# A change to a kernel

A Trainium2 kernel in raw Bass. Each change is traced through the code before it is run; then its result is given, and at the end why.

## The inputs

From the reference program:

~~~python
kernel_name = 'mk_gps_d2_gnn_r32_1842f0'
~~~

The reference program's inputs, by name, type and shape:

~~~text
x: float32 [625, 1024]
src: int32 [10625]
dst: int32 [10625]
edge_weight: float32 [10625]
L0_gnn_W: float32 [1024, 1024]
L0_mix_gamma1: float32 [1024]
L0_mix_beta1: float32 [1024]
L0_mix_wq: float32 [1024, 16, 64]
L0_mix_wk: float32 [1024, 16, 64]
L0_mix_wv: float32 [1024, 16, 64]
L0_mix_wo: float32 [16, 64, 1024]
L0_mix_w1: float32 [1024, 128]
L0_mix_b1: float32 [128]
L0_mix_w2: float32 [128, 1024]
L0_mix_b2: float32 [1024]
L0_ffn_gate_w: float32 [1024, 8]
L0_ffn_gate_up_w: float32 [8, 1024, 128]
L0_ffn_down_w: float32 [8, 64, 1024]
L1_gnn_rms_w: float32 [1024]
L1_gnn_W_down: float32 [1024, 256]
L1_gnn_Wl: float32 [256, 256]
L1_gnn_Wr: float32 [256, 256]
L1_gnn_att: float32 [4, 64]
L1_gnn_W_up: float32 [256, 1024]
L1_mix_Wq: float32 [1024, 1024]
L1_mix_Wk: float32 [1024, 1024]
L1_mix_Wv: float32 [1024, 1024]
L1_mix_Wo: float32 [1024, 1024]
L1_mix_bo: float32 [1024]
L1_mix_proj: float32 [266, 64]
L1_ffn_gate_w: float32 [16, 1024]
L1_ffn_We1: float32 [16, 511, 1024]
L1_ffn_be1: float32 [16, 511]
L1_ffn_We3: float32 [16, 511, 1024]
L1_ffn_be3: float32 [16, 511]
L1_ffn_We2: float32 [16, 1023, 512]
L1_ffn_be2: float32 [16, 1023]
L1_ffn_Ws1: float32 [1023, 1024]
L1_ffn_bs1: float32 [1023]
L1_ffn_Ws3: float32 [1023, 1024]
L1_ffn_bs3: float32 [1023]
L1_ffn_Ws2: float32 [1023, 1024]
L1_ffn_bs2: float32 [1023]
~~~

## The kernel

This version passes the check below. Parts that the changes do not touch are left out, as marked.

~~~python
from contextlib import ExitStack
import concourse.bass as bass
from concourse import mybir
F32 = mybir.dt.float32
BF16 = mybir.dt.bfloat16
F32R = mybir.dt.float32r
F16 = mybir.dt.float16
I32 = mybir.dt.int32
ACT = mybir.ActivationFunctionType
ALU = mybir.AluOpType
AX = mybir.AxisListType
P = 128
N = 625
T = 5
R = N // T
D = 1024
K = D // P
HALF = 512
HEADS, DH = 16, 64
EB = 85
EDGES = EB * R
M = 266
GH, GD = 4, 64
HID = GH * GD
NE0, FF0 = 8, 64
NE1, INTER = 16, 512
SLOTS_W = 6
# ... lines 28 to 34 left out
        self.sem, self.n = sem, 0
    def mark(self, ins, by=1):
        ins.then_inc(self.sem, by)
        self.n += by
        return self.n
# ... lines 40 to 48 left out
        self.sum = sb(name + "_sum", [R, T], scope=scope)
        self.pick = sb(name + "_pick", [R, T], scope=scope)
        self.rank = sb(name + "_rank", [R, ne], scope=scope)
class Ring:
    def __init__(self, banks, filled, emptied):
        self.banks, self.filled, self.emptied = banks, filled, emptied
        self.made = self.taken = 0
    def produce(self, pe):
        if self.made >= len(self.banks):
            pe.wait_ge(self.emptied, self.made - len(self.banks) + 1)
        self.made += 1
        return self.banks[(self.made - 1) % len(self.banks)]
    def consume(self, eng):
        self.taken += 1
        eng.wait_ge(self.filled, self.taken)
        return self.banks[(self.taken - 1) % len(self.banks)]
    def wait_empty(self, eng):
        if self.made:
            eng.wait_ge(self.emptied, self.made)
class Weights:
    def __init__(self, ring, loaded):
        self.ring, self.loaded = ring, loaded
# ... lines 71 to 73 left out
    def issue(self, sp, until=None):
        while self.issued < (len(self.sources) if until is None else until):
# ... lines 76 to 82 left out
            sp.dma_start(self.ring[:, slot, 0:src.shape[1]], src).then_inc(self.loaded[slot], 16)
            self.issued += 1
    def free(self, sem, value):
        self.freed.append((sem, value))
# ... lines 87 to 91 left out
def tok(t):
    return slice(t * R, (t + 1) * R)
def gps_kernel(nc, a, out):
    ctx = ExitStack()
    with ctx:
        def sem(name):
            return ctx.enter_context(nc.semaphore(name))
        def sb(name, shape, dt=F32, scope=ctx):
            return scope.enter_context(nc.sbuf_tensor(name, shape, dt))
# ... lines 101 to 112 left out
        ident = sb("ident", [P, P])
# ... lines 114 to 122 left out
        banks = [ctx.enter_context(nc.psum_tensor(f"bank{i}", [P, HALF], F32)) for i in range(8)]
        d_filled, d_emptied = sem("d_filled"), sem("d_emptied")
        s_filled, s_emptied = sem("s_filled"), sem("s_emptied")
        dring = Ring(banks[0:4], d_filled, d_emptied)
        sring = Ring(banks[4:8], s_filled, s_emptied)
        wt = Weights(wring, [sem(f"weights_in_{i}") for i in range(SLOTS_W)])
# ... lines 129 to 131 left out
        pool_step = Steps(sem("pool_step"))
# ... lines 133 to 137 left out
        wt.sources = (
            [a["L0_W"][i] for i in range(2)] + [a["L0_wq"][i] for i in range(2)]
            + [a["L0_wk"][i] for i in range(2)] + [a["L0_wv"][i] for i in range(2)]
            + [a["L0_wo"][i] for i in range(2)] + [a["L0_mlp"]]
            + [a["L0_gate_up"][i] for i in range(2)] + [a["L0_down"]]
            + [a["L1_gnn_in"]]
# ... lines 144 to 149 left out
        wt.slot_of = ([n % SLOTS_W for n in range(MIX_LOADS)] + [n % 3 for n in range(MIX_LOADS, FFN_LOADS)]
                      + [3, 4, 5])
        ln_calls = [0]
        def after(eng, steps):
            eng.wait_ge(steps.sem, steps.n)
# ... lines 155 to 194 left out
        def pe_transposes(pe, src, chunks=K):
            for k in range(chunks):
                ring = (dring, sring)[k % 2]
                bank = ring.produce(pe)
                for t in range(4):
                    ins = pe.transpose(bank[:, tok(t)], src[:, t, k * P:(k + 1) * P], ident[0:R, 0:R])
                ins.then_inc(ring.filled, 1)
            for g in range(chunks // 4):
                ring = (dring, sring)[g % 2]
                bank = ring.produce(pe)
                for j in range(4):
                    k = 4 * g + j
                    ins = pe.transpose(bank[:, tok(j)], src[:, 4, k * P:(k + 1) * P], ident[0:R, 0:R])
                ins.then_inc(ring.filled, 1)
        def evac_transposes(eng, ring, parity, dst, put, chunks=K, scaled=False):
            for k in range(parity, chunks, 2):
                bank = ring.consume(eng)
                put(dst[:, k, 0:4 * R], bank[:, 0:4 * R], k).then_inc(ring.emptied, 1)
            for g in range(parity, chunks // 4, 2):
                bank = ring.consume(eng)
                if not scaled:
                    put(dst[:, 4 * g:4 * g + 4, 4 * R:N],
                        bank[:, 0:4 * R].rearrange("p (k r) -> p k r", k=4), 4 * g)\
                        .then_inc(ring.emptied, 1)
                else:
                    for j in range(4):
                        ins = put(dst[:, 4 * g + j, 4 * R:N], bank[:, tok(j)], 4 * g + j)
                    ins.then_inc(ring.emptied, 1)
        def pe_wait_evacuated(pe):
            dring.wait_empty(pe)
            sring.wait_empty(pe)
        def pe_gemm_rows(pe, act_t, halves=2, chunks=K, beside=None):
            for h in range(halves):
                w = wt.take(pe)
                for t in range(T):
                    bank = dring.produce(pe)
                    for k in range(chunks):
                        ins = pe.matmul(bank[0:R, :], act_t[:, k, tok(t)], w[:, k * HALF:(k + 1) * HALF],
                                        start=(k == 0), stop=(k == chunks - 1))
                    ins.then_inc(d_filled, 1)
                    if t == T - 1:
# ... lines 236 to 252 stand in the diff
                for t in range(T):
                    bank = dring.produce(pe)
                    for k in range(chunks):
                        ins = pe.matmul(bank[0:R, :], act_t[:, k, tok(t)],
                                        w[:, k * D + h * HALF:k * D + (h + 1) * HALF],
                                        start=(k == 0), stop=(k == chunks - 1))
                    ins.then_inc(d_filled, 1)
            wt.free(dring.filled, dring.made)
        def rows_tiles(v, halves=2):
# ... lines 262 to 271 stand in the diff
        l0_gnn = scope()
        support = sb("support", [R, T, D], scope=l0_gnn)
        src_i = sb("src_i", [R, EB], I32, scope=l0_gnn)
        dst_i = sb("dst_i", [R, EB], I32, scope=l0_gnn)
        edge_w = sb("edge_w", [R, EB], scope=l0_gnn)
        x_in = [sem(f"x_in_{t}") for t in range(T)]
        s1 = scope()
        xn_t = sb("xn_t", [P, K, N], scope=s1)
        ln1 = sb("ln1", [R, T, D], scope=s1)
        with nc.Block() as block:
            @block.gpsimd
            def _(pool):
                pool_step.mark(pool.memset(ones[:], 1.0))
                pool_step.mark(pool.memset(ident[:], 0.0))
                after(pool, pool_step)
                pool.affine_select(out=ident[:], in_=ident[:], compare_op=ALU.not_equal, fill=1.0, base=0,
                                   pattern=[[-1, P]], channel_multiplier=1).then_inc(consts_made, 1)
            @block.vector
            def _(v):
# ... lines 291 to 301 left out
                evac_transposes(v, dring, 0, ln1_t, lambda o, i, k: v.tensor_scalar(
                    o, i, gb[:, 0, k:k + 1], gb[:, 1, k:k + 1], ALU.mult, ALU.add), scaled=True)
            @block.scalar
            def _(s):
                act_ln_root(s)
                evac_transposes(s, sring, 1, xn_t, lambda o, i, k: s.activation(o, i, ACT.Copy))
                act_ln_root(s)
                s.wait_ge(consts_in, 32)
                evac_transposes(s, sring, 1, ln1_t, lambda o, i, k: s.activation(
# ... lines 311 to 321 left out
            def _(sp):
                for t in range(T):
                    sp.dma_start(support[:, t, :], a["x"][tok(t), :]).then_inc(x_in[t], 16)
# ... lines 325 to 331 left out
        NC = N + 1
# ... lines 333 to 344 left out
        for t in range(T):
            at = t * NC
# ... lines 347 to 351 left out
        with nc.Block() as block:
# ... lines 353 to 355 left out
            def edge_hots(v, b, s):
                v.tensor_scalar(hot_src[:, s, :], node_h[:], src_f[:, b], None, ALU.is_equal).then_inc(hots_made, 1)
                for part in range(2):
                    v.tensor_scalar(hot_dst[:, s, part, :], node_h[:], dst_f[:, b], part_f[:, part, b],
                                    ALU.is_equal, ALU.mult).then_inc(hots_made, 1)
# ... lines 361 to 406 left out
        with nc.Block() as block:
# ... lines 408 to 417 left out
            def _(pe):
                after(pe, adj_copied)
                for h in range(2):
                    for t in range(T):
# ... lines 422 to 425 left out
                        ins.then_inc(d_filled, 1)
            @block.sync
            def _(sp):
                for t in range(T):
                    sp.wait_ge(d_emptied, dring.made - T + t + 1)
                    sp.dma_start(agg_d[tok(t), :], agg[:, t, :]).then_inc(scratch_out, 16)
# ... lines 432 to 444 left out
        with nc.Block() as block:
# ... lines 446 to 450 left out
            def _(pe):
# ... lines 452 to 456 left out
                pe.wait_ge(pool_step.sem, pool_step.n)
                for p in range(K):
# ... lines 459 to 463 left out
                    ins.then_inc(d_filled, 1)
                pe_wait_evacuated(pe)
                for t in range(T):
                    for p0, n in GROUPS:
# ... lines 468 to 471 left out
                        ins.then_inc(d_filled, 1)
# ... lines 473 to 477 left out
            def _(v):
# ... lines 479 to 482 left out
                v.wait_ge(pool_step.sem, pool_step.n)
                for t, cols, bank in rows_tiles(v):
                    h0 = cols.start // DH
                    v.tensor_copy(vplus[:, t, h0:h0 + HALF // DH, 0:DH],
                                  bank.rearrange("r (h d) -> r h d", d=DH)).then_inc(d_emptied, 1)
                for p in range(K):
                    bank = dring.consume(v)
                    v.tensor_copy(kvs[0:DH, p, 0:DH + 1], bank[0:DH, 0:DH + 1])
                    v.tensor_copy(kvs[DH:P, p, DH + 1:PAIR], bank[DH:P, DH + 1:PAIR]).then_inc(d_emptied, 1)
                for t in range(T):
                    for p0, n in GROUPS:
# ... lines 494 to 497 left out
                        v.tensor_tensor(kp[:, t, hs.start * DH:hs.stop * DH].rearrange("r (h d) -> r h d", d=DH),
                                        bank[:, :, 0:DH], den[:, hs].unsqueeze(2).to_broadcast([R, 2 * n, DH]),
                                        ALU.mult).then_inc(d_emptied, 1)
# ... lines 501 to 515 left out
        with nc.Block() as block:
            @block.tensor
            def _(pe):
# ... lines 519 to 529 left out
                for h in range(2):
                    for t in range(T):
                        bank = dring.produce(pe)
                        pe.matmul(bank[0:R, :], mid_t[:, tok(t)], w[:, D + h * HALF:D + (h + 1) * HALF],
                                  start=True, stop=True).then_inc(d_filled, 1)
# ... lines 535 to 561 left out
            def _(s):
# ... lines 563 to 566 left out
                for at, n in TOKEN_PIECES:
                    bank = sring.consume(s)
                    s.activation(mid_t[:, at:at + n], bank[:, 0:n], ACT.Gelu, bias=b1_col[:, 0:1])\
                        .then_inc(s_emptied, 1)
# ... lines 571 to 585 left out
        rows = sb("rows", [R, T, D], scope=s5)
# ... lines 587 to 593 left out
        def pe_logits(pe, act_t, gate, ne):
# ... lines 595 to 599 left out
            ins.then_inc(d_filled, 1)
# ... lines 601 to 628 left out
        def act_router(s, r, call):
            s.wait_ge(router_sem[0], call)
            s.activation(r.p[:], r.p[:], ACT.Exp).then_inc(router_sem[1], 1)
# ... lines 632 to 635 left out
        with nc.Block() as block:
# ... lines 637 to 652 left out
            def _(v):
                dve_layer_norm(v, res, rows, 1e-5, halves_done=True)
                evac_transposes(v, dring, 0, x_t, lambda o, i, k: v.tensor_copy(o, i))
                v.wait_ge(pool_step.sem, pool_step.n)
# ... lines 657 to 694 left out
        mix = scope()
        x_buf = sb("x_buf", [P, T * D], scope=mix)
        x1_t = x_buf[:, 0:K * N].rearrange("p (k n) -> p k n", n=N)
# ... lines 698 to 704 left out
        with nc.Block() as block:
            @block.tensor
            def _(pe):
# ... lines 708 to 713 left out
                for m in range(2):
                    for at, n in TOKEN_PIECES:
# ... lines 716 to 719 left out
                        ins.then_inc(d_filled, 1)
                pe_wait_evacuated(pe)
                for t in range(T):
                    bank = dring.produce(pe)
                    for side in range(2):
                        for k in range(2):
                            at = K * HID + side * 2 * HID + k * HID
                            ins = pe.matmul(bank[0:R, side * HID:(side + 1) * HID], down_t[:, k, tok(t)],
                                            w[:, at:at + HID], start=(k == 0), stop=(k == 1))
                    ins.then_inc(d_filled, 1)
                wt.free(dring.filled, dring.made)
            @block.vector
            def _(v):
# ... lines 733 to 735 left out
                v.wait_ge(s_emptied, turned_tiles[1])
                for k in range(0, K, 2):
                    v.tensor_scalar(g_t[:, k, :], x1_t[:, k, :], gb[:, 2, k:k + 1], None, ALU.mult).then_inc(g_made, 1)
# ... lines 739 to 741 left out
                for m in range(2):
                    for at, n in TOKEN_PIECES:
                        bank = dring.consume(v)
                        v.tensor_copy(down_t[:, m, at:at + n], bank[:, 0:n]).then_inc(d_emptied, 1)
# ... lines 746 to 749 left out
            def _(s):
                act_ln_root(s)
                evac_transposes(s, sring, 1, x1_t, lambda o, i, k: s.activation(o, i, ACT.Copy))
                s.wait_ge(d_emptied, turned_tiles[0])
                s.wait_ge(s_emptied, turned_tiles[1])
                for k in range(1, K, 2):
                    s.activation(g_t[:, k, :], x1_t[:, k, :], ACT.Copy, scale=gb[:, 2, k:k + 1]).then_inc(g_made, 1)
                act_ln_root(s)
            @block.sync
            def _(sp):
# ... lines 760 to 762 left out
                wt.issue(sp)
                sp.wait_ge(scratch_out, 16 * (T + 2))
        s6.close()
        EBL = EB + T
        GB = 5
        GROUPS_E = EB // GB
        gat_buf = wring[:, 3:6, :].rearrange("p s c -> p (s c)")
        gat_at = [0]
        def carve(floats, rows=R):
            gat_at[0] += floats
            return gat_buf[0:rows, gat_at[0] - floats:gat_at[0]]
        logit = carve(EBL * GH).rearrange("r (b h) -> r b h", h=GH)
        top_e = carve(EBL * GH).rearrange("r (b h) -> r b h", h=GH)
        att_b = carve(HID)
        src1_i, dst1_i, self_i = carve(EB).bitcast(I32), carve(EB).bitcast(I32), carve(T).bitcast(I32)
        dst1_f = carve(EBL)
        segtop = carve(T * GH).rearrange("r (t h) -> r t h", h=GH)
        node1_h = carve(NC // 2).bitcast(F16)[:, 0:N]
        at_dst = carve(NC).bitcast(BF16).rearrange("r (s n) -> r s n", s=2)[:, :, 0:N]
        highest = carve(GH * N).rearrange("r (h n) -> r h n", h=GH)
        gl = carve(2 * GB * HID).rearrange("r (s b c) -> r s b c", s=2, b=GB)
        gr = carve(2 * GB * HID).rearrange("r (s b c) -> r s b c", s=2, b=GB)
        lrelu_flat = carve(GB * HID)
        lrelu = lrelu_flat.rearrange("r (b c) -> r b c", b=GB)
# ... lines 787 to 800 stand in the diff
            for j in range(GB):
                b = g * GB + j
                for table, index, to in ((xl_d, src1_i, gl), (xr_d, dst1_i, gr)):
                    if g < GROUPS_E:
                        pool.indirect_dma_start(
                            out=to[:, g % 2, j, :], out_offset=None, in_=table,
                            in_offset=bass.IndirectOffsetOnAxis(ap=index[:, b:b + 1], axis=0))\
                            .then_inc(gathered[g % 2], 16)
                    else:
                        pool.dma_start(to[:, g % 2, j, :], table[tok(j), :]).then_inc(gathered[g % 2], 16)
        def edge_logits(v, g):
            v.wait_ge(gathered[g % 2], 2 * GB * 16 * (g // 2 + 1))
            if g:
                after(v, gat_step)
            gat_step.mark(v.tensor_tensor(lrelu, gl[:, g % 2, :, :], gr[:, g % 2, :, :], ALU.add))
            after(v, gat_step)
            v.sem_inc(group_used, 1)
            gat_step.mark(v.scalar_tensor_tensor(out=lrelu, in0=lrelu, scalar=0.2, in1=lrelu,
                                                 op0=ALU.mult, op1=ALU.max))
            after(v, gat_step)
            gat_step.mark(v.tensor_tensor(lrelu, lrelu, att_b.unsqueeze(1).to_broadcast([R, GB, HID]), ALU.mult))
            after(v, gat_step)
# ... lines 823 to 828 stand in the diff
            v.wait_ge(seg_step, (GH + 1) * b + 1)
            for h in range(GH):
                v.scalar_tensor_tensor(out=highest[:, h, :], in0=at_dst[:, b % 2, :], scalar=logit[:, b, h:h + 1],
# ... lines 832 to 872 stand in the diff
                        pe.matmul(bank[0:R, 0:M], k1_t[p0:p0 + DH, h // 2, tok(t)], proj[p0:p0 + DH, :],
                                  start=True, stop=True).then_inc(d_filled, 1)
                pe_gemm_rows(pe, x1_t, beside=key_products)
                pe.wait_ge(pool_step.sem, pool_step.n)
                for side in range(2):
# ... lines 878 to 886 stand in the diff
                pe.wait_ge(dve_step.sem, dve_step.n + 1)
                bank = dring.produce(pe)
                pe.transpose(bank[0:HEADS, 0:R], hmax[:], ident[0:R, 0:R]).then_inc(d_filled, 1)
                pe.wait_ge(dve_step.sem, dve_step.n + 2 + 1)
                bank = dring.produce(pe)
                pe.matmul(bank[0:R, 0:HEADS], ones[0:HEADS, 0:R], gdiag[:], start=True, stop=True)\
                    .then_inc(d_filled, 1)
            @block.vector
            def _(v):
                v.wait_ge(gat_consts, 2)
                v.wait_ge(gat_in, 48)
                v.tensor_copy(node1_h, node1_i)
                v.memset(highest, NO_EDGE)
# ... lines 900 to 917 stand in the diff
                    v.tensor_copy(v1[:, t, h0:h0 + HALF // DH, 0:DH],
                                  bank.rearrange("r (h d) -> r h d", d=DH)).then_inc(d_emptied, 1)
                    for u in range(n * KMAX_U, (n + 1) * KMAX_U):
# ... lines 921 to 933 stand in the diff
                bank = dring.consume(v)
                dve_step.mark(v.tensor_reduce(gmax[:], bank[0:HEADS, 0:R], AX.X, ALU.max))
                after(v, dve_step)
                v.sem_inc(d_emptied, 1)
                dve_step.mark(v.tensor_scalar(gdiag[:], ident[0:HEADS, 0:HEADS], gmax[:, 0:1], None, ALU.mult))
                bank = dring.consume(v)[0:R, 0:HEADS]
                v.tensor_tensor(neg_k[:], neg_k[:], bank.unsqueeze(1).to_broadcast([R, T, HEADS]),
# ... lines 941 to 948 stand in the diff
                        squared.mark(s.activation(sq[:, k % 2, :], buf[:, k, :], ACT.Square))
            @block.sync
            def _(sp):
                sp.dma_start(src1_i, a["src"]).then_inc(gat_in, 16)
                sp.dma_start(dst1_i, a["dst"]).then_inc(gat_in, 16)
                sp.dma_start(att_b, a["att"].to_broadcast([R, HID])).then_inc(gat_in, 16)
                wt.issue(sp)
        s7.close()
# ... lines 957 to 978 stand in the diff
                pe_wait_evacuated(pe)
                for u in range(UNITS + Q_LAG + 3):
                    h, t, p0 = u // T, u % T, DH * (u // T % 2)
                    if u < UNITS:
                        if u >= 1:
                            pe.wait_ge(hsem["k_exp"], u)
                        pe.matmul(banks[0][0:R, 0:M], k1_t[p0:p0 + DH, h // 2, tok(t)], proj[p0:p0 + DH, :],
                                  start=True, stop=True).then_inc(hsem["k_prod"], 1)
                    q = u - Q_LAG
                    if 0 <= q < UNITS:
                        h, t, p0 = q // T, q % T, DH * (q // T % 2)
                        if q >= 2:
                            pe.wait_ge(hsem["q_exp"], q - 1)
                        pe.matmul(banks[1 + q % 2][0:R, 0:M], q1_t[p0:p0 + DH, h // 2, tok(t)], proj[p0:p0 + DH, :],
                                  start=True, stop=True).then_inc(hsem["q_prod"], 1)
                    k = u - 1
                    if 0 <= k < UNITS:
                        h, t = k // T, k % T
# ... lines 997 to 1005 stand in the diff
                    if 0 <= q < UNITS:
                        h, t = q // T, q % T
# ... lines 1008 to 1026 stand in the diff
                    if 0 <= t < T:
                        if t == 0:
                            pe.wait_ge(seg_step, EBL * (GH + 1))
# ... lines 1030 to 1036 stand in the diff
                pe_wait_evacuated(pe)
# ... lines 1038 to 1047 stand in the diff
                        h, t = q // T, q % T
                        v.wait_ge(hsem["q_prod"], q + 1)
                        dve_step.mark(v.tensor_reduce(q_top[:, q % 2, 0:1], banks[1 + q % 2][0:R, 0:M], AX.X, ALU.max))
                        after(v, dve_step)
                        v.tensor_tensor(q_top[:, q % 2, 1:2], neg_q[:, t, h:h + 1], q_top[:, q % 2, 0:1],
                                        ALU.subtract).then_inc(hsem["q_top_made"], 1)
# ... lines 1054 to 1066 stand in the diff
                                        row_den[:].unsqueeze(2).to_broadcast([R, T, DH]), ALU.mult)\
                            .then_inc(hsem["o_copied"], 1)
                    k = u - 2
                    if 0 <= k < UNITS and k % T == T - 1:
                        h = k // T
                        v.wait_ge(hsem["k_used"], k + 1)
# ... lines 1073 to 1084 stand in the diff
                for t, cols, bank in rows_tiles(v):
                    v.tensor_tensor(res[:, t, cols], bank, res[:, t, cols], ALU.add).then_inc(d_emptied, 1)
                v.wait_ge(d_emptied, dring.taken)
                for t in range(T):
                    dve_step.mark(v.tensor_tensor(res[:, t, :].rearrange("r (a c) -> r a c", a=2),
                                                  res[:, t, :].rearrange("r (a c) -> r a c", a=2), bo, ALU.add))
            @block.scalar
            def _(s):
                s.wait_ge(ratio_set, 1)
                for u in range(UNITS + Q_LAG + 2):
                    if u < UNITS:
                        h, t = u // T, u % T
                        s.wait_ge(hsem["k_prod"], u + 1)
                        if u >= 2:
                            s.wait_ge(hsem["k_used"], u - 1)
                        s.activation(kf[:, u % 2, :], banks[0][0:R, 0:M], ACT.Exp, bias=neg_k[:, t, h:h + 1])\
                            .then_inc(hsem["k_exp"], 1)
                    q = u - Q_LAG - 2
                    if 0 <= q < UNITS:
# ... lines 1104 to 1114 stand in the diff
                                     bias=eps_ratio[0:R, 0:1]).then_inc(hsem["k_feat"], 1)
                    q = u - Q_LAG
                    if 0 <= q < UNITS:
# ... lines 1118 to 1130 stand in the diff
                pool.wait_ge(tops_in, 16)
                for b in range(EB):
                    pool.indirect_dma_start(out=top_e[:, b, :], out_offset=None, in_=segmax_d,
                                            in_offset=bass.IndirectOffsetOnAxis(ap=dst1_i[:, b:b + 1], axis=0))\
                        .then_inc(tops_in, 16)
            @block.sync
            def _(sp):
                sp.wait_ge(hsem["q_used"], UNITS)
                sp.dma_start(bo, a["L1_bo"].to_broadcast([R, D]).rearrange("r (a c) -> r a c", a=2)).then_inc(bias_in, 16)
                wt.issue(sp)
        s8.close()
        mix.close()
        s11 = scope()
        W_MSG = HID + GH
        gx = sb("gx", [R, 2, GB, HID], scope=s11)
# ... lines 1146 to 1151 left out
        gden = sb("gden", [R, T, GH], scope=s11)
# ... lines 1153 to 1156 left out
        with nc.Block() as block:
            @block.gpsimd
            def _(pool):
                for g in range(GROUPS_E + 1):
                    if g >= 2:
                        pool.wait_ge(group_done, g - 1)
                    for j in range(GB):
                        b = g * GB + j
                        if g < GROUPS_E:
# ... lines 1166 to 1169 left out
                        else:
                            pool.dma_start(gx[:, g % 2, j, :], xl_d[tok(j), :]).then_inc(gathered2[g % 2], 16)
            @block.vector
            def _(v):
                v.wait_ge(tops_in, 16 * (EB + 1))
                v.tensor_copy(top_e[:, EB:EBL, :], segtop).then_inc(seg_step, 1)
                v.wait_ge(seg_step, EBL * (GH + 1) + 1)
                v.tensor_tensor(logit, logit, top_e, ALU.subtract).then_inc(seg_step, 1)
                v.wait_ge(act_out.sem, act_out.n + 1)
                for b in range(EBL + 1):
                    g, j, s = b // GB, b % GB, b % 3
                    if b < EBL:
                        if j == 0:
                            v.wait_ge(gathered2[g % 2], 16 * GB * (g // 2 + 1))
# ... lines 1184 to 1199 left out
                for t in range(T):
                    if t == 0:
                        v.wait_ge(msg_used.sem, EBL)
# ... lines 1203 to 1219 left out
            def _(s):
                s.wait_ge(seg_step, EBL * (GH + 1) + 2)
# ... lines 1222 to 1228 left out
            def _(pe):
# ... lines 1230 to 1241 left out
                for k in range(2):
# ... lines 1243 to 1245 left out
                    ins.then_inc(d_filled, 1)
# ... lines 1247 to 1249 left out
                ins.then_inc(d_filled, 1)
# ... lines 1251 to 1274 left out
        before = sb("before", [R, T + 1, NE1], scope=s12)
# ... lines 1276 to 1297 left out
        def load_expert(sp, expert, m, slot):
            sp.dma_start(wring[:, slot, :], expert_rows[bass.ds(expert * 3 + m, 1), :, :]
                         .rearrange("m p c -> (m p) c")).then_inc(wt.loaded[slot], 16)
        with nc.Block() as block:
            @block.tensor
            def _(pe):
# ... lines 1304 to 1326 left out
                pe.matmul(bank[0:R, T * NE1:(T + 1) * NE1], ones[0:R, 0:R], before[:, T, :],
                          start=True, stop=True).then_inc(d_filled, 1)
                pe_gemm_cols(pe, x3_t)
                pe.wait_ge(squares_made, 2 * K)
                for at, n in TOKEN_PIECES:
                    bank = dring.produce(pe)
                    pe.matmul(bank[0:1, 0:n], ones[:, 0:1], sq_sum[:, at:at + n], start=True, stop=True)\
                        .then_inc(d_filled, 1)
# ... lines 1335 to 1337 left out
            def _(v):
# ... lines 1339 to 1387 left out
                for n, (m, cols, bank) in enumerate(cols_tiles(v)):
                    v.wait_ge(half_made, n + 1)
                    v.scalar_tensor_tensor(out=hid_t[:, m, cols], in0=bank, scalar=bs13[:, 1, m:m + 1],
                                           in1=hid_t[:, m, cols], op0=ALU.add, op1=ALU.mult).then_inc(d_emptied, 1)
# ... lines 1392 to 1402 left out
            def _(s):
# ... lines 1404 to 1406 left out
                for m in range(K):
                    for at, n in TOKEN_PIECES:
                        bank = sring.consume(s)
                        s.activation(hid_t[:, m, at:at + n], bank[:, 0:n], ACT.Silu, bias=bs13[:, 0, m:m + 1])\
                            .then_inc(s_emptied, 1)
                        s.wait_ge(s_emptied, sring.taken)
                        s.sem_inc(half_made, 1)
                s.wait_ge(time_clipped, 1)
                for at, n in TOKEN_PIECES:
                    s.activation(hid_t[0:1, 0, at:at + n], hid_sq[0:1, at:at + n], ACT.Sqrt).then_inc(time_made, 1)
            @block.gpsimd
            def _(pool):
# ... lines 1419 to 1438 left out
                for m in range(K):
                    for at, cols in TOKEN_PIECES:
# ... lines 1441 to 1445 left out
                        pool.tensor_tensor(sq_sum[:, at:at + cols], sq_sum[:, at:at + cols],
                                           hid_sq[:, at:at + cols], ALU.add).then_inc(squares_made, 1)
# ... lines 1448 to 1453 left out
            def _(sp):
# ... lines 1455 to 1466 left out
                for j in range(2):
                    expert = sp.value_load(expert_i[0:1, j:j + 1], min_val=0, max_val=NE1 - 1)
                    for m in range(3):
                        sp.wait_ge(*wt.freed[len(wt.sources) - SLOTS_W + 3 * j + m])
# ... lines 1471 to 1493 left out
        with nc.Block() as block:
# ... lines 1495 to 1510 left out
            def _(pe):
                pe_wait_evacuated(pe)
                def transposes(s):
                    for bank, k0, filled in ((bank_ta, 0, ta_filled), (bank_tb, 4, tb_filled)):
# ... lines 1515 to 1517 left out
                        ins.then_inc(filled, 1)
                def routed(j, i, s, first):
                    pe.wait_ge(picked_made, 2 * j + 2)
                    for m, (bank, filled) in enumerate(((bank_g, g_filled), (bank_u, u_filled))):
                        pe.wait_ge(wt.loaded[3 * s + m], 16 * i + 16 * (SLOT_LOADS[3 * s + m] + 1))
# ... lines 1523 to 1528 left out
                        ins.then_inc(filled, 1)
                    pe.wait_ge(picked_in[1 - s], 16 * i + 16 * (s + 1))
                    transposes(1 - s)
                    pe.wait_ge(wt.loaded[3 * s + 2], 16 * i + 16 * (SLOT_LOADS[3 * s + 2] + 1))
# ... lines 1533 to 1580 left out
            def _(s):
# ... lines 1582 to 1586 left out
                s.activation(picked_t[:, 0, 0:4, :], evac(), ACT.Copy).then_inc(picked_made, 1)
                def routed(j, i, p, first):
                    s.wait_ge(biases_in[p], 32 * i + 32)
                    s.wait_ge(g_filled, j + 1)
                    for c in range(4):
                        ins = s.activation(gate_t[:, p, c, :], bank_g[:, c * BLK:(c + 1) * BLK], ACT.Silu,
                                           bias=b13[:, p, c:c + 1])
                    ins.then_inc(gates_made, 1)
                    s.wait_ge(ta_filled, j + 2)
                    s.activation(picked_t[:, 1 - p, 0:4, :], evac(), ACT.Copy).then_inc(picked_made, 1)
# ... lines 1597 to 1650 left out
        with nc.Block() as block:
# ... lines 1652 to 1743 left out
            def _(sp):
                for t in range(T):
                    sp.wait_ge(joined.sem, joined.n - T + t + 1)
                    sp.dma_start(out[tok(t), :], res[:, t, :]).then_inc(out_in, 16)
# ... lines 1748 to 1811 left out
~~~

## The check

Each version is built for the chip and then run in the instruction-level simulator with its race detector on. The run must end, and the outputs must be finite and agree with the reference within bounds. A version can fail by a data race, a semaphore race, a deadlock, NaN or inf, wrong values, a read of memory that it has not written, or a refusal by the build. The simulator fills memory that was never written with NaN and refuses most reads of bytes that still belong to an earlier tile.

## Change 1, to the kernel above

~~~diff
--- before.py
+++ after.py
@@ -236,17 +236,17 @@
                         wt.free(dring.filled, dring.made)
                     if beside:
                         beside(h * T + t)
-        def pe_gemm_cols(pe, act_t, halves=2, chunks=K):
+        def pe_gemm_cols(pe, act_t, halves=2, chunks=K, ring=dring):
             for h in range(halves):
                 w = wt.take(pe)
                 for m in range(4):
                     for at, n in TOKEN_PIECES:
-                        bank = dring.produce(pe)
+                        bank = ring.produce(pe)
                         for k in range(chunks):
                             ins = pe.matmul(bank[:, 0:n], w[:, k * HALF + m * P:k * HALF + (m + 1) * P],
                                             act_t[:, k, at:at + n], start=(k == 0), stop=(k == chunks - 1))
-                        ins.then_inc(d_filled, 1)
-                wt.free(dring.filled, dring.made)
+                        ins.then_inc(ring.filled, 1)
+                wt.free(ring.filled, ring.made)
         def pe_gemm_slot(pe, act_t, chunks):
             w = wt.take(pe)
             for h in range(2):
@@ -262,10 +262,10 @@
             for h in range(halves):
                 for t in range(T):
                     yield t, slice(h * HALF, (h + 1) * HALF), dring.consume(v)[0:R, :]
-        def cols_tiles(v, halves=2):
+        def cols_tiles(eng, halves=2, ring=dring):
             for m in range(4 * halves):
                 for at, n in TOKEN_PIECES:
-                    yield m, slice(at, at + n), dring.consume(v)[:, 0:n]
+                    yield m, slice(at, at + n), ring.consume(eng)[:, 0:n]
         l0 = scope()
         ln1_buf = sb("ln1_buf", [P, T * D], scope=l0)
         ln1_t = ln1_buf[:, 0:K * N].rearrange("p (k n) -> p k n", n=N)
@@ -787,14 +787,13 @@
         node1_i = lrelu_flat[:, 0:N].bitcast(I32)
         assert gat_at[0] <= 3 * 4096
         NO_EDGE = -3e38
-        HEAD_START = 20
+        WIDE = 104
         gathered = [sem("gathered_0"), sem("gathered_1")]
         group_used = sem("group_used")
         gat_step, gat_consts = Steps(sem("gat_step")), sem("gat_consts")
         gat_in = sem("gat_in")
         seg_step = sem("seg_step")
         tops_in = sem("tops_in")
-        LATE_GROUPS = 16
         def gather_group(pool, g):
             if g >= 2:
                 pool.wait_ge(group_used, g - 1)
@@ -823,6 +822,16 @@
             gat_step.mark(v.tensor_reduce(
                 logit[:, g * GB:(g + 1) * GB, :].rearrange("r b h -> r (b h)"),
                 lrelu.rearrange("r b (h d) -> r (b h) d", d=GD), AX.X, ALU.add))
+        def gat_until(v, us):
+            while gat_done[0] < len(gat_items) and sum(x[0] for x in gat_items[:gat_done[0] + 1]) <= us:
+                _, g, b = gat_items[gat_done[0]]
+                if b is None:
+                    edge_logits(v, g)
+                else:
+                    if b % GB == 0:
+                        after(v, gat_step)
+                    edge_highest(v, b)
+                gat_done[0] += 1
         def edge_highest(v, b):
             v.tensor_scalar(at_dst[:, b % 2, :], node1_h, dst1_f[:, b:b + 1], NO_EDGE, ALU.not_equal, ALU.mult)\
                 .then_inc(seg_step, 1)
@@ -832,41 +841,52 @@
                                        in1=highest[:, h, :], op0=ALU.add, op1=ALU.max).then_inc(seg_step, 1)
         q1_t = sb("q1_t", [P, K, N], scope=mix)
         k1_t = sb("k1_t", [P, K, N], scope=mix)
-        v1 = sb("v1", [R, T, HEADS, DH + 1], scope=mix)
+        v1_flat = sb("v1_flat", [R, T * HEADS * (DH + 1) + WIDE], scope=mix)
+        v1 = v1_flat[:, 0:T * HEADS * (DH + 1)].rearrange("r (t h d) -> r t h d", t=T, h=HEADS)
         neg_q = sb("neg_q", [R, T, HEADS], scope=mix)
         neg_k = sb("neg_k", [R, T, HEADS], scope=mix)
         s7 = scope()
         sq = sb("sq", [P, 2, N], scope=s7)
-        pair_sel = sb("pair_sel", [P, 2], scope=s7)
+        SEL = 100
+        pair_sel = sb("pair_sel", [P, SEL + HEADS - 2], scope=s7)
         kmax = sb("kmax", [R, T, HEADS], scope=s7)
         hmax = sb("hmax", [R, HEADS], scope=s7)
         gmax = sb("gmax", [HEADS, 1], scope=s7)
         gdiag = sb("gdiag", [HEADS, HEADS], scope=s7)
         DN = float(DH) ** -0.25
         KMAX_U = HEADS * T // (2 * T)
-        qk_tiles = dring.made
+        qk_tiles = sring.made
+        gat_items = []
+        for g in range(GROUPS_E + 1):
+            gat_items.append((6.1, g, None))
+            gat_items.extend((3.7, g, b) for b in range(g * GB, (g + 1) * GB))
+        gat_done = [0]
+        GAT_FREE, GAT_STEP = 122.0, 6.5
+        EARLY_GROUPS = sum(b is None and sum(x[0] for x in gat_items[:i + 1]) <= GAT_FREE + GAT_STEP * 2 * T
+                           for i, (_, g, b) in enumerate(gat_items))
         squared, squares_used = Steps(sem("squared")), sem("squares_used")
         with nc.Block() as block:
             @block.gpsimd
             def _(pool):
                 pool_step.mark(pool.memset(v1[:, :, :, DH:DH + 1], 1.0))
+                pool_step.mark(pool.memset(v1_flat[:, T * HEADS * (DH + 1):], 0.0))
                 pool_step.mark(pool.memset(pair_sel[:], 0.0))
                 after(pool, pool_step)
-                pool_step.mark(pool.memset(pair_sel[0:DH, 0:1], -0.5))
-                pool_step.mark(pool.memset(pair_sel[DH:P, 1:2], -0.5))
+                pool_step.mark(pool.memset(pair_sel[0:DH, HEADS - 2:HEADS - 1], -0.5))
+                pool_step.mark(pool.memset(pair_sel[DH:P, HEADS - 1:HEADS], -0.5))
                 after(pool, pool_step)
                 pool.iota(node1_i, [[1, N]], base=0, channel_multiplier=0).then_inc(gat_consts, 1)
                 pool.iota(self_i, [[R, T]], base=0, channel_multiplier=1).then_inc(gat_consts, 1)
                 pool.wait_ge(gat_in, 48)
-                for g in range(LATE_GROUPS + 2):
+                for g in range(EARLY_GROUPS + 2):
                     gather_group(pool, g)
             @block.tensor
             def _(pe):
-                pe_gemm_cols(pe, x1_t)
-                pe_gemm_cols(pe, x1_t)
-                keys_made = dring.made
+                pe_gemm_cols(pe, x1_t, ring=sring)
+                pe_gemm_cols(pe, x1_t, ring=sring)
+                keys_made = sring.made
                 def key_products(n):
-                    pe.wait_ge(d_emptied, keys_made)
+                    pe.wait_ge(s_emptied, keys_made)
                     for u in range(n * KMAX_U, (n + 1) * KMAX_U):
                         h, t, p0 = u // T, u % T, DH * (u // T % 2)
                         bank = dring.produce(pe)
@@ -878,9 +898,11 @@
                     bank = dring.produce(pe)
                     for k in range(K):
                         pe.wait_ge(squared.sem, side * K + k + 1)
+                        at = HEADS - 2 - 2 * k
                         for t in range(T):
-                            ins = pe.matmul(bank[0:R, t * HEADS + 2 * k:t * HEADS + 2 * k + 2],
-                                            sq[:, k % 2, tok(t)], pair_sel[:], start=True, stop=True)
+                            ins = pe.matmul(bank[0:R, t * SEL:(t + 1) * SEL], sq[:, k % 2, tok(t)],
+                                            pair_sel[:, at:at + SEL], start=(k == 0 and t == 0), stop=(k == K - 1),
+                                            skip_group_check=True)
                         ins.then_inc(squares_used, 1)
                     pe.wait_ge(squares_used, (side + 1) * K)
                     pe.sem_inc(d_filled, 1)
@@ -900,18 +922,7 @@
                 v.tensor_copy(dst1_f[:, 0:EB], dst1_i)
                 v.tensor_copy(dst1_f[:, EB:EBL], self_i).then_inc(gat_consts, 1)
                 v.wait_ge(gat_consts, 3)
-                tile = group = 0
-                for buf in (q1_t, k1_t):
-                    for m, cols, bank in cols_tiles(v):
-                        v.tensor_scalar(buf[:, m, cols], bank, DN, None, ALU.mult).then_inc(d_emptied, 1)
-                        tile += 1
-                        if tile % 3 == 0:
-                            edge_logits(v, group)
-                            group += 1
-                            after(v, gat_step)
-                            for b in range(2 * group - 2, 2 * group):
-                                edge_highest(v, b)
-                assert 2 * group == HEAD_START
+                gat_until(v, GAT_FREE)
                 v.wait_ge(pool_step.sem, pool_step.n)
                 for n, (t, cols, bank) in enumerate(rows_tiles(v)):
                     h0 = cols.start // DH
@@ -921,13 +932,9 @@
                         product = dring.consume(v)
                         v.tensor_reduce(kmax[:, u % T, u // T:u // T + 1], product[0:R, 0:M], AX.X, ALU.max)\
                             .then_inc(d_emptied, 1)
-                    if cols.start or t % 2 == 0:
-                        if group < LATE_GROUPS:
-                            edge_logits(v, group)
-                            group += 1
-                assert group == LATE_GROUPS
+                    gat_until(v, GAT_FREE + GAT_STEP * (n + 1))
                 for neg in (neg_q, neg_k):
-                    bank = dring.consume(v)[0:R, 0:T * HEADS].rearrange("r (t h) -> r t h", h=HEADS)
+                    bank = dring.consume(v)[0:R, 0:T * SEL].rearrange("r (t h) -> r t h", h=SEL)[:, :, 0:HEADS]
                     v.tensor_copy(neg[:], bank).then_inc(d_emptied, 1)
                 v.wait_ge(d_emptied, dring.taken)
                 dve_step.mark(v.tensor_reduce(hmax[:], kmax[:].rearrange("r t h -> r h t"), AX.X, ALU.max))
@@ -941,8 +948,11 @@
                                 ALU.subtract).then_inc(d_emptied, 1)
             @block.scalar
             def _(s):
+                for buf in (q1_t, k1_t):
+                    for m, cols, bank in cols_tiles(s, ring=sring):
+                        s.activation(buf[:, m, cols], bank, ACT.Copy, scale=DN).then_inc(s_emptied, 1)
+                s.wait_ge(s_emptied, qk_tiles + 32)
                 for side, buf in enumerate((q1_t, k1_t)):
-                    s.wait_ge(d_emptied, qk_tiles + 16 * (side + 1))
                     for k in range(K):
                         if side or k >= 2:
                             s.wait_ge(squares_used, side * K + k - 1)
@@ -957,22 +967,25 @@
         o1 = x_buf[0:R, :].rearrange("r (t d) -> r t d", d=D)
         s8 = scope()
         kf = sb("kf", [R, 2, M], scope=s8)
-        qf = sb("qf", [R, 2, M], scope=s8)
-        qf_t = sb("qf_t", [P, 2, 3, R], scope=s8)
-        context = sb("context", [P, 2, 3, DH + 1], scope=s8)
+        MC = 89
+        qf = sb("qf", [R, 2, 3 * MC], scope=s8)
+        qf_t = sb("qf_t", [MC, 2, 3, R], scope=s8)
+        context = carve(2 * 3 * 2 * (DH + 1), rows=MC).rearrange("p (s c d) -> p s c d", s=2, c=3)
+        assert gat_at[0] <= 3 * 4096
         q_top = sb("q_top", [R, 2, 2], scope=s8)
         row_den = sb("row_den", [R, T], scope=s8)
         eps_ratio = sb("eps_ratio", [P, 1], scope=s8)
         ratio_set = sem("ratio_set")
         bo = q1_t[0:R, 0:2, 0:HALF]
-        CH = ((0, P), (P, P), (2 * P, M - 2 * P))
+        CH = ((0, MC), (MC, MC), (2 * MC, M - 2 * MC))
         RATIO, EPS_F = float(M) ** -0.5, 1e-4
-        UNITS, Q_LAG = HEADS * T, T + 1
+        UNITS, Q_LAG = HEADS * T, T
         hs_names = ("k_prod", "k_exp", "k_feat", "k_used", "q_prod", "q_top_made", "q_exp", "q_turned",
                     "q_feat", "q_used", "ctx_copied", "o_copied")
         hsem = {n: sem(n) for n in hs_names}
-        SEG_UNIT = 76
+        SEG_UNIT = UNITS + 1
         seg_turned, seg_reduced = sem("seg_turned"), sem("seg_reduced")
+        features_set = sem("features_set")
         with nc.Block() as block:
             @block.tensor
             def _(pe):
@@ -997,9 +1010,10 @@
                         pe.wait_ge(hsem["k_feat"], k + 1)
                         if t == 0 and h >= 2:
                             pe.wait_ge(hsem["ctx_copied"], h - 1)
+                        at = (t * HEADS + h) * (DH + 1)
                         for c, (m0, m) in enumerate(CH):
-                            ins = pe.matmul(banks[4 + h % 2][0:m, c * (DH + 1):(c + 1) * (DH + 1)], kf[:, k % 2, m0:m0 + m],
-                                            v1[:, t, h, :], start=(t == 0 and c == 0), stop=(t == T - 1),
+                            ins = pe.matmul(banks[4 + h % 2][0:m, c * WIDE:(c + 1) * WIDE], kf[:, k % 2, m0:m0 + m],
+                                            v1_flat[:, at:at + WIDE], start=(t == 0 and c == 0), stop=(t == T - 1),
                                             skip_group_check=True)
                         ins.then_inc(hsem["k_used"], 1)
                     q = u - Q_LAG - 3
@@ -1008,19 +1022,23 @@
                         pe.wait_ge(hsem["q_feat"], q + 1)
                         if t == 0:
                             pe.wait_ge(hsem["ctx_copied"], h + 1)
-                        if t == 0 and h >= 1:
-                            pe.wait_ge(hsem["o_copied"], h)
+                        if t == 0 and h >= 2:
+                            pe.wait_ge(hsem["o_copied"], h - 1)
+                        at = t * (DH + 1)
                         for c, (m0, m) in enumerate(CH):
-                            ins = pe.matmul(banks[6][0:R, t * (DH + 1):(t + 1) * (DH + 1)], qf_t[0:m, q % 2, c, :],
-                                            context[0:m, h % 2, c, :], start=(c == 0), stop=(c == 2))
+                            ins = pe.matmul(banks[6 + h % 2][0:R, at:at + 2 * (DH + 1)], qf_t[0:m, q % 2, c, :],
+                                            context[0:m, h % 2, c, :], start=(c == 0), stop=(c == 2),
+                                            skip_group_check=True)
                         ins.then_inc(hsem["q_used"], 1)
                     q = u - Q_LAG - 1
                     if 0 <= q < UNITS:
                         pe.wait_ge(hsem["q_exp"], q + 1)
                         if q >= 1:
                             pe.wait_ge(hsem["q_feat"], q)
-                        for c, (m0, m) in enumerate(CH):
-                            ins = pe.transpose(banks[3][0:m, c * R:(c + 1) * R], qf[:, q % 2, m0:m0 + m],
+                        if q == 0:
+                            pe.wait_ge(features_set, 2)
+                        for c in range(3):
+                            ins = pe.transpose(banks[3][0:MC, c * R:(c + 1) * R], qf[:, q % 2, c * MC:(c + 1) * MC],
                                                ident[0:R, 0:R])
                         ins.then_inc(hsem["q_turned"], 1)
                     t = u - SEG_UNIT
@@ -1030,7 +1048,7 @@
                         else:
                             pe.wait_ge(seg_reduced, t)
                         for h in range(GH):
-                            ins = pe.transpose(banks[7][0:R, h * P:h * P + R], highest[:, h, tok(t)], ident[0:R, 0:R])
+                            ins = pe.transpose(banks[0][0:R, h * P:h * P + R], highest[:, h, tok(t)], ident[0:R, 0:R])
                         ins.then_inc(seg_turned, 1)
                 pe.wait_ge(hsem["o_copied"], HEADS)
                 pe_transposes(pe, o1)
@@ -1038,10 +1056,10 @@
                 pe_gemm_rows(pe, k1_t)
             @block.vector
             def _(v):
-                for g in range(LATE_GROUPS, GROUPS_E + 1):
-                    edge_logits(v, g)
-                after(v, gat_step)
-                merged = HEAD_START
+                begun = sum(x[0] for x in gat_items[:gat_done[0]])
+                rest = sum(x[0] for x in gat_items[gat_done[0]:])
+                v.memset(qf[:, :, M:3 * MC], 0.0).then_inc(features_set, 1)
+                v.memset(context[:, :, :, DH + 1:], 0.0).then_inc(features_set, 1)
                 for u in range(UNITS + Q_LAG + 4):
                     q = u - Q_LAG
                     if 0 <= q < UNITS:
@@ -1054,13 +1072,13 @@
                     t = u - SEG_UNIT - 1
                     if 0 <= t < T:
                         v.wait_ge(seg_turned, t + 1)
-                        v.tensor_reduce(segtop[:, t, :], banks[7][0:R, 0:GH * P].rearrange(
+                        v.tensor_reduce(segtop[:, t, :], banks[0][0:R, 0:GH * P].rearrange(
                             "r (h c) -> r h c", c=P)[:, :, 0:R], AX.X, ALU.max).then_inc(seg_reduced, 1)
                     q = u - Q_LAG - 3
                     if 0 <= q < UNITS and q % T == T - 1:
                         h = q // T
                         v.wait_ge(hsem["q_used"], q + 1)
-                        rows_o = banks[6][0:R, 0:T * (DH + 1)].rearrange("r (t d) -> r t d", d=DH + 1)
+                        rows_o = banks[6 + h % 2][0:R, 0:T * (DH + 1)].rearrange("r (t d) -> r t d", d=DH + 1)
                         dve_step.mark(v.reciprocal(row_den[:], rows_o[:, :, DH]))
                         after(v, dve_step)
                         v.tensor_tensor(o1[:, :, h * DH:(h + 1) * DH], rows_o[:, :, 0:DH],
@@ -1073,12 +1091,11 @@
                         if h >= 2:
                             v.wait_ge(hsem["q_used"], (h - 1) * T)
                         for c, (m0, m) in enumerate(CH):
-                            ins = v.tensor_copy(context[0:m, h % 2, c, :], banks[4 + h % 2][0:m, c * (DH + 1):(c + 1) * (DH + 1)])
+                            ins = v.tensor_copy(context[0:m, h % 2, c, 0:DH + 1],
+                                                banks[4 + h % 2][0:m, c * WIDE:c * WIDE + DH + 1])
                         ins.then_inc(hsem["ctx_copied"], 1)
-                    if merged < EBL and u > 3:
-                        edge_highest(v, merged)
-                        merged += 1
-                assert merged == EBL
+                    gat_until(v, begun + rest * (u + 1) / (UNITS - 4) + 1e-3)
+                assert gat_done[0] == len(gat_items)
                 v.wait_ge(hsem["o_copied"], HEADS)
                 evac_transposes(v, dring, 0, k1_t, lambda o, i, k: v.tensor_copy(o, i))
                 v.wait_ge(bias_in, 48)
@@ -1104,11 +1121,9 @@
                         s.wait_ge(hsem["q_turned"], q + 1)
                         if q >= 2:
                             s.wait_ge(hsem["q_used"], q - 1)
-                        turned = banks[3][:, 0:3 * R].rearrange("p (c r) -> p c r", r=R)
-                        s.activation(qf_t[:, q % 2, 0:2, :], turned[:, 0:2, :], ACT.Identity, scale=RATIO,
-                                     bias=eps_ratio[:, 0:1])
-                        s.activation(qf_t[0:CH[2][1], q % 2, 2, :], turned[0:CH[2][1], 2, :], ACT.Identity,
-                                     scale=RATIO, bias=eps_ratio[0:CH[2][1], 0:1]).then_inc(hsem["q_feat"], 1)
+                        turned = banks[3][0:MC, 0:3 * R].rearrange("p (c r) -> p c r", r=R)
+                        s.activation(qf_t[:, q % 2, :, :], turned, ACT.Identity, scale=RATIO,
+                                     bias=eps_ratio[0:MC, 0:1]).then_inc(hsem["q_feat"], 1)
                     if u < UNITS:
                         s.wait_ge(hsem["k_exp"], u + 1)
                         s.activation(kf[:, u % 2, :], kf[:, u % 2, :], ACT.Identity, scale=RATIO,
@@ -1118,13 +1133,15 @@
                         s.wait_ge(hsem["q_top_made"], q + 1)
                         if q >= 2:
                             s.wait_ge(hsem["q_turned"], q - 1)
-                        s.activation(qf[:, q % 2, :], banks[1 + q % 2][0:R, 0:M], ACT.Exp, bias=q_top[:, q % 2, 1:2])\
+                        if q == 0:
+                            s.wait_ge(features_set, 2)
+                        s.activation(qf[:, q % 2, 0:M], banks[1 + q % 2][0:R, 0:M], ACT.Exp, bias=q_top[:, q % 2, 1:2])\
                             .then_inc(hsem["q_exp"], 1)
                 evac_transposes(s, sring, 1, k1_t, lambda o, i, k: s.activation(o, i, ACT.Copy))
             @block.gpsimd
             def _(pool):
                 pool.memset(eps_ratio[:], EPS_F * RATIO).then_inc(ratio_set, 1)
-                for g in range(LATE_GROUPS + 2, GROUPS_E + 1):
+                for g in range(EARLY_GROUPS + 2, GROUPS_E + 1):
                     gather_group(pool, g)
                 pool.wait_ge(seg_reduced, T)
                 pool.dma_start(segmax_d.rearrange("(t p) h -> p t h", p=R), segtop).then_inc(tops_in, 16)
~~~

### Trace

1. Hunks in order.
- `pe_gemm_cols` and `cols_tiles` gain `ring=dring`.
- `HEAD_START` and `LATE_GROUPS` go, `WIDE` comes.
- `gat_until` walks a cost list.
- `v1` becomes a view of `v1_flat` with 104 spare columns; `pair_sel` becomes [128, 114].
- The q/k GEMMs move to `sring` (banks 4-7) and ScalarE evacuates them.
- The squares matmuls become 100 columns wide and accumulate.
- s8: chunks 89/89/88; `qf` has 267 columns; `context` is carved from `gat_buf`; `Q_LAG` 5; outputs alternate banks 6/7; segment transposes move to bank 0; `features_set` is new.

2. Rings. Is every other caller unchanged? `pe_gemm_cols(pe, x3_t)` and `cols_tiles(v)` take the default, so they still use `dring`. In s7, PE makes 2 GEMMs × 2 halves × 4 m × 2 pieces = 32 tiles on `sring`. ScalarE consumes 32, each with `.then_inc(s_emptied, 1)`. `qk_tiles = sring.made` is read before the block, and `s.wait_ge(s_emptied, qk_tiles + 32)` precedes the squares, so ScalarE reads its own `q1_t`/`k1_t` only after completion. PE products read `k1_t` after `pe.wait_ge(s_emptied, keys_made)`. Weights are freed on `ring.filled, ring.made`, matching the semaphore incremented. `ACT.Copy` with a scale is an ordinary ACTIVATE reading PSUM.

3. Graph schedule. Each group costs 6.1 + 5·3.7 = 24.6. The s7 limit is 122 + 65 = 187. Group 7's logits land at 178.3 and group 8's would be 202.9, so `EARLY_GROUPS` = 8. Could Pool wait for a group that VectorE does not do in s7? Pool gathers 0..9, and g=9 waits `group_used` ≥ 8, which groups 0..7 supply. The last `gat_until` argument is 122 + 6.5·10, the same number. s7 ends after b=36 (185.7).

4. In s8 Pool gathers 10..17. Gather 10 waits `group_used` 9, from logits 8, whose data came in s7. Each gather g is issued only after logits g-2 complete, so `gathered[g % 2]` never mixes two groups. The s8 limit reaches begun + rest + 0.001 at u=75, since (75+1)/76 = 1, and the final assert holds. `edge_highest` at b%5==0 is preceded by `after(v, gat_step)`; later b of that group follow the same wait. Starting s8 at b=37 needs none, as b=35 already waited. `seg_step` is 5 per b, 450 in all, which agrees with the PE wait.

5. Squares. For k=0, at=14, slice 14:114; for k=7, at=0, slice 0:100. The -0.5 columns 14 and 15 land at output 2k and 2k+1. Everything else was set to 0 and PE waits `pool_step.n`. Does `start` only at k=0,t=0 lose data? The PSUM page of the Trainium skill says `first_mm` clears bits over the whole 2 KiB bank for the quadrants written, and later matmuls overwrite where clear. Output rows 0:125 cover four quadrants throughout. So t=1..4 at k=0 overwrite, and k≥1 adds. Columns reach 500 of 512. VectorE reads columns 0:16 of each 100, the right heads.

6. Key features. `at` = (t·16+h)·65; the last is 5135, ending 5239, inside 5304. Bytes past a head are later heads of `v1`, written in s7, or the pad memset by Pool, so nothing unwritten is read. Output chunks sit at 0, 104, 208, ending 312. Start at t=0,c=0 covers 89 rows, meaning quadrants 0..2; chunks of 89 and 88 rows touch the same quadrants. The copy takes 65 columns of each chunk into `context[0:m, ...]`.

7. Carve. The running total is 720, 976, 1151, 1241, 1261, 1574, 2200, 4700, 7260, 9820, 11100; plus 780 gives 11880 ≤ 12288. d = 780/6 = 130. Columns 65:130 are zeroed by VectorE. Who orders the first PE read? PE waits `features_set` 2 at q=0, in u=6; the first output matmul is u=8. Row 88 of chunk 2 is never read, as m=88. The slot loads behind `wt.issue` are partly left out, but that in s8 waits `q_used` UNITS, after the last use of `context`.

8. Query side. `qf` column 266 is zeroed under `features_set`, and exp writes 0:266. Three transposes fill bank 3 rows 0:89, columns 0:375, and the single ACTIVATE reads exactly that. Its bias `eps_ratio[0:MC]` is covered by `ratio_set`.

9. Output overlap. Unit t writes columns 65t..65t+130, so t also puts zeros in t+1's columns. Does this spoil t+1? Its own `start=(c == 0)` comes later and overwrites. Earlier t-1 columns are untouched, because clearing bits keeps data. The t=4 spill, 325:390, is unread. Bank reuse: head h waits `o_copied` ≥ h-1, so head h-2 has been read.

10. Lag 5, deadlock question. At PE iteration 5h+8 the wait is `ctx_copied` h+1, given by VectorE at 5h+6, which needs `k_used` from PE 5h+5 and `q_prod` from PE 5h+6. Context reuse needs `q_used` (h-1)·5, from PE 5h+2. PE's transpose at u needs `q_feat` u-6, that is unit u-7 from ScalarE iteration u, which needs PE u's own k product, already issued, and transposes of u-1. No cycle appears. Ends: PE u≤87 reaches q=79 at u-8; ScalarE u≤86 reaches q=79 at u-7; VectorE u≤88 suffices.

11. Bank 0 for segments. The first transposes are at u=81. The k=79 context matmul at u=80 waited `k_feat` 80, hence k_exp 80, so ScalarE has finished bank 0. Later ones wait `seg_reduced` t. After the loop, `pe_transposes` may reuse bank 0 without waiting `seg_reduced` 5. The last reduce is VectorE iteration 86, while `o_copied` 16 comes at 87 from a later VectorE instruction, and the PSUM page calls that queue strict FIFO. Between them VectorE also waits on `dve_step`. PE's wait on `o_copied` HEADS therefore covers it.

12. Space. mix grows 416 bytes and s7 about 448. s8 loses `context` (1560) and gains 8. Before the change s8 held about 8.9 KB against s7's 5.5 KB; now s7 holds about 5.9 KB and s8 about 7.3 KB, each plus 416. The peak of this phase falls.

13. Weighing. No fault was traced. The riskiest new access is the overlapped 130-column output reading the context pad, closed by `pe.wait_ge(features_set, 2)` and the next unit's `start=(c == 0)`. Remaining doubt lies in left-out lines, such as the weight issue loop and the wring dtype. The forecast is a pass.

Verdict before the run: it passes the check (chance of passing: 87 in 100).

### Result

The version passed the check. It also gave the right result on a Trainium2 chip.

## Why change 1 passed

A near version deadlocked:

~~~text
DeadlockException: Deadlock detected!
simulate(): machine quiescent with 64 timeline(s) still parked — deadlock:
  core 0 I-2984: parked on SemWait { wait: SyncWait { sync_type: semaphore, id: 138, ant_name: Some("group_used"), wait_mode: sem_ge_imm, wait_value: Some(6), wait_reg: None }, receive_overhead_ns: 8 }
  core 0 I-3323: parked on SemWait { wait: SyncWait { sync_type: semaphore, id: 103, ant_name: Some("s_emptied"), wait_mode: sem_ge_imm, wait_value: Some(51), wait_reg: None }, receive_overhead_ns: 29 }
[cut]
~~~

From that version to this one:

~~~diff
--- before.py
+++ after.py
@@ -862,5 +862,7 @@
             gat_items.extend((3.7, g, b) for b in range(g * GB, (g + 1) * GB))
         gat_done = [0]
-        EARLY_GROUPS = 10
+        GAT_FREE, GAT_STEP = 122.0, 6.5
+        EARLY_GROUPS = sum(b is None and sum(x[0] for x in gat_items[:i + 1]) <= GAT_FREE + GAT_STEP * 2 * T
+                           for i, (_, g, b) in enumerate(gat_items))
         squared, squares_used = Steps(sem("squared")), sem("squares_used")
         with nc.Block() as block:
@@ -921,5 +923,5 @@
                 v.tensor_copy(dst1_f[:, EB:EBL], self_i).then_inc(gat_consts, 1)
                 v.wait_ge(gat_consts, 3)
-                gat_until(v, 122.0)
+                gat_until(v, GAT_FREE)
                 v.wait_ge(pool_step.sem, pool_step.n)
                 for n, (t, cols, bank) in enumerate(rows_tiles(v)):
@@ -931,5 +933,5 @@
                         v.tensor_reduce(kmax[:, u % T, u // T:u // T + 1], product[0:R, 0:M], AX.X, ALU.max)\
                             .then_inc(d_emptied, 1)
-                    gat_until(v, 122.0 + 6.5 * (n + 1))
+                    gat_until(v, GAT_FREE + GAT_STEP * (n + 1))
                 for neg in (neg_q, neg_k):
                     bank = dring.consume(v)[0:R, 0:T * SEL].rearrange("r (t h) -> r t h", h=SEL)[:, :, 0:HEADS]
@@ -947,8 +949,9 @@
             @block.scalar
             def _(s):
-                for side, buf in enumerate((q1_t, k1_t)):
+                for buf in (q1_t, k1_t):
                     for m, cols, bank in cols_tiles(s, ring=sring):
                         s.activation(buf[:, m, cols], bank, ACT.Copy, scale=DN).then_inc(s_emptied, 1)
-                    s.wait_ge(s_emptied, qk_tiles + 16 * (side + 1))
+                s.wait_ge(s_emptied, qk_tiles + 32)
+                for side, buf in enumerate((q1_t, k1_t)):
                     for k in range(K):
                         if side or k >= 2:
~~~

The easiest place to break was ScalarE's new order in s7. PE issues both column GEMMs (32 `sring` tiles, four banks) and then `pe_gemm_rows` before any squares matmul increments `squares_used`. ScalarE waits on that from k=2. The passing code drains all 32 tiles first, up to `s.wait_ge(s_emptied, qk_tiles + 32)`.

The near version ran side 0's squares after 16 tiles. ScalarE stopped for `squares_used`, while PE filled four banks with key tiles and its fifth `produce` waited for `s_emptied` at `qk_tiles` + 17. The printed wait for 51 is likely that one, giving `qk_tiles` = 34; the instruction's engine is not named.

The parked `group_used` ≥ 6 fits as a consequence. `gat_until(v, 122.0)` reaches the logits of groups 0..4 (104.5) and gives 5. VectorE then needs row tiles from the stuck PE, and Pool's gather 7 waits for 6.

`EARLY_GROUPS = 10` was likely a second deadlock, not run: gather 10 would need 9, while s7 supplies 8. The computed value 8 stops at gather 9.

The deciding rule, that a consumer must not wait on work its producer issues only after needing banks the consumer has not yet freed, comes from the code; the message agrees.

The trace in hindsight. Step 3 decided one real risk: with `EARLY_GROUPS` 8, gather 9 needs 8 and groups 0..7 supply it. Step 2 quoted the 32-tile wait only as read protection and never tested the ScalarE/PE cycle in s7; step 10 traced deadlock in s8 alone. Step 4 is false in "issued only after logits g-2 complete": `v.sem_inc(group_used, 1)` follows the first ADD, the last read of `gl` and `gr`, so the slot is still safe. The other recounted figures hold, among them 5239 of 5304, carve 11880 of 12288, and 7720 bytes against 8856. Step 7 left the weight issue loop partly open as unprinted. The simulator and chip results settle that doubt for these inputs.

To carry over. When an engine takes over emptying a PSUM ring, check that it frees every bank its producer needs on the way to a later signal before it waits on that signal. Where another engine's loop bound counts that work, recount it against what the block really supplies.
